# A change to a kernel

A Trainium2 kernel in raw Bass. Each change is traced through the code before it is run; then its result is given, and at the end why.

## The inputs

From the reference program:

~~~python
kernel_name = 'mk_macaron_d2_jaxref_r8_85de09'
~~~

The reference program's inputs, by name, type and shape:

~~~text
L0_attn_in_features: float32 [4, 512, 128]
L0_attn_q_proj_weight: float32 [128, 128]
L0_attn_k_proj_weight: float32 [128, 128]
L0_attn_v_proj_weight: float32 [128, 128]
L0_attn_o_proj_weight: float32 [128, 128]
L0_ffn_gate_w: float32 [16, 128]
L0_ffn_gate_bias: float32 [16]
L0_ffn_Wg: float32 [16, 64, 128]
L0_ffn_Wu: float32 [16, 64, 128]
L0_ffn_Wd: float32 [16, 128, 64]
L0_ffn_Ws_g: float32 [128, 128]
L0_ffn_Ws_u: float32 [128, 128]
L0_ffn_Ws_d: float32 [128, 128]
L1_attn_Wa: float32 [128, 128]
L1_attn_Wx: float32 [128, 128]
L1_attn_ba: float32 [128]
L1_attn_bx: float32 [128]
L1_attn_Lam: float32 [128]
L1_ffn_wg: float32 [128, 8]
L1_ffn_w1: float32 [8, 128, 512]
L1_ffn_b1: float32 [8, 512]
L1_ffn_w2: float32 [8, 512, 128]
L1_ffn_b2: float32 [8, 128]
~~~

## The kernel

This version passes the check below. Parts that the changes do not touch are left out, as marked.

~~~python
from contextlib import ExitStack
import concourse.bass as bass
from concourse import mybir
F32 = mybir.dt.float32
F32R = mybir.dt.float32r
BF16 = mybir.dt.bfloat16
U32 = mybir.dt.uint32
ALU = mybir.AluOpType
ACT = mybir.ActivationFunctionType
X = mybir.AxisListType.X
XY = mybir.AxisListType.XY
P = 128
B, S = 4, 512
TB = S // P
NT = B * TB
E0, I0, G0, TOPG, TOPK = 16, 64, 4, 2, 4
NH, DH = 16, 8
HG = NH // 4
E1, H1 = 8, 512
CAP = B * S // E1
HC = H1 // P
R_TOK, R_GATE, R_MEAN, R_RSTD, ROW = P, P + 1, P + 2, P + 3, P + 4
EPS = 1e-5
BIG = 1e30
C_ID, C_TRI, C_MASK, C_ME, C_MG, C_NI8, C_E256, C_CQ, C_CK, C_KB, C_TOK = 0, 128, 256, 384, 896, 928, 936, 944, 945, 946, 947
C_N = 963
W_UNIT = (0, 1024, 2048)
W_GATE = 2304
W_N = 2320
Q_OFF, K_OFF, V_OFF, O_OFF, A_OFF, X_OFF, G_OFF, PJ_N = 0, 512, 1024, 1152, 1280, 1408, 1536, 1544
V_LAM, V_BA, V_BX, V_B1 = 0, 1, 2, 3
ST_F0, ST_AT, ST_F1, ST_M0, ST_RG, ST_M1 = range(6)
Q_UNITS = ([(0, 0, 4, P)] + [(1, h, 2, 2 * P) for h in (0, 2)] + [(2, h, 1, 3 * P) for h in range(4)] +
           [(3, h, 1, 4 * P) for h in range(4)])
K_UNITS = ([(0, h, 1, 4 * P) for h in range(4)] + [(1, h, 1, 3 * P) for h in range(4)] +
           [(2, h, 2, 2 * P) for h in (0, 2)] + [(3, 0, 4, P)])
UN = len(K_UNITS)
K_LAST = [max(n for n, u in enumerate(K_UNITS) if u[0] == k) for k in range(TB)]
def build(nc, x_in, wup, wdn, proj, w1, w2, vecs, bias0, b2, consts, out):
    ctx = ExitStack()
    with ctx:
        def sb(name, shape, dt=F32):
            return ctx.enter_context(nc.sbuf_tensor(name, shape, dt))
        def sem(name):
            return ctx.enter_context(nc.semaphore(name))
        xs = sb("xs", [P, NT, ROW])
        xn = sb("xn", [P, NT, P])
        stats = sb("stats", [P, 2, TB, 6])
        veps = sb("veps", [P, 2, TB])
        mhalf = sb("mhalf", [P, TB])
        xh = [sb(f"xh{i}", [P, S], F32R) for i in range(3)]
        xl = [sb(f"xl{i}", [P, S], F32R) for i in range(3)]
        cst = sb("cst", [P, C_N])
        identb = sb("identb", [P, P], BF16)
        maskb = sb("maskb", [P, P], BF16)
        trib = sb("trib", [P, P], BF16)
        onesb = sb("onesb", [P, P], BF16)
        meb = sb("meb", [P, 512], BF16)
        mgb = sb("mgb", [P, 32], BF16)
        arena_f = sb("arena_f", [P, 8192])
        arena_r = sb("arena_r", [P, 8192], F32R)
        stage = arena_f[:, 0:4096]
        wuh = sb("wuh", [P, W_N], F32R)
        wul = sb("wul", [P, W_N], F32R)
        wds = sb("wds", [P, 9, P])
        pjh = sb("pjh", [P, PJ_N], F32R)
        pjl = sb("pjl", [P, PJ_N], F32R)
        w1h, w1l = arena_r[:, 0:4096], arena_r[:, 4096:8192]
        w2s = arena_f[:, 4096:8192].rearrange("p (c m) -> p c m", m=P)
        vec = sb("vec", [P, V_B1 + E1 * HC])
        b0s = sb("b0s", [P, E0])
        b2s = sb("b2s", [P, E1, P])
        sp_t = sb("sp_t", [P, 8])
        sil = sb("sil", [P, 2, 512])
        act = sb("act", [P, 3, 512])
        actT = sb("actT", [P, 2, 512])
        sig = sb("sig", [P, TB * E0])
        sfc = sb("sfc", [P, TB * E0])
        msk = sb("msk", [P, TB * E0])
        gt4 = sb("gt4", [P, 6, TB * G0 * 2])
        cmpg = sb("cmpg", [P, TB, G0, 2, G0], BF16)
        cmpe = sb("cmpe", [P, TB, E0, 2, E0], BF16)
        rank = sb("rank", [P, TB * E0])
        tsum = sb("tsum", [P, 3, TB])
        cw = sb("cw", [P, 2, TB, E0])
        qraw = [sb(f"qraw{i}", [P, S], F32R) for i in range(2)]
        qaug = [sb(f"qaug{i}", [P, S], F32R) for i in range(2)]
        qkh = sb("qkh", [P, S], F32R)
        krow = [sb(f"krow{i}", [P, S], F32R) for i in range(2)]
        kz = [arena_r[:, 2048 * i:2048 * i + 2048].rearrange("p (h s) -> p h s", h=4) for i in range(3)]
        va = [arena_f[:, 4096 + 2048 * i:6144 + 2048 * i].rearrange("p (t h c) -> p t h c", h=NH, c=32)
              for i in range(2)]
        mpad = [sb(f"mpad{i}", [P, TB, P]) for i in range(2)]
        pt = [arena_f[:, S * i:S * i + S] for i in range(8)]
        pair = sb("pair", [P, 2048])
        ots = [pair[:, S * i:S * i + S] for i in range(2)]
        orec = sb("orec", [P, TB, 4])
        oh_, ol_ = sb("oh_", [P, S], F32R), sb("ol_", [P, S], F32R)
        otok = [pair[:, 1024 + S * i:1024 + S * i + S].rearrange("p (t h c) -> p t h c", t=TB, h=NH) for i in range(2)]
        lg, ex, wt, we = (sb(n, [P, 2 * TB, E1]) for n in ("lg", "ex", "wt", "we"))
        t4 = sb("t4", [P, 7, 2 * TB])
        ohb = sb("ohb", [P, NT, E1], BF16)
        idx_s, idx_t = sb("idx_s", [P, NT], U32), sb("idx_t", [P, NT], U32)
        xd = sb("xd", [P, NT, ROW])
        xe = [sil[:, i, 0:CAP].rearrange("p (t d) -> p t d", d=P) for i in range(2)]
        dh, dl = ([x[i][:, 0:CAP] for i in range(2)] for x in (xh, xl))
        hT = [pair[:, 1024 * i:1024 * i + 1024].rearrange("p (c t) -> p c t", c=HC) for i in range(2)]
        eos = [act[:, i, 0:CAP].rearrange("p (t d) -> p t d", d=P) for i in range(2)]
        empty = sb("empty", [P, ROW])
        rr, ii = arena_f[:, 0:2048], arena_f[:, 2048:4096]
        xf = sb("xf", [P, B * S])
        aa = xn[:, :, :].rearrange("p t d -> p (t d)")
        c8, one = sb("c8", [P, 1]), sb("one", [P, 1])
        ps = ctx.enter_context(nc.psum_tensor("ps", [P, 8, 512], F32))
        GU = [ps[:, 2 * i:2 * i + 2, :] for i in range(2)]
        TRB = [ps[:, 4 + i, :] for i in range(2)]
        YB = ps[:, 6, :]
        MB = ps[:, 7, :]
        SL = [ps[:, i, :] for i in range(6)]
        disp = [nc.dram_tensor(f"disp{m}", (E1 * CAP, ROW), F32, kind="Internal").ap() for m in range(2)]
        x_mid = nc.dram_tensor("x_mid", (B * S, P), F32, kind="Internal").ap()
        tok_out = [x_mid, out]
        ident = cst[:, C_ID:C_ID + P]
        def bank(op):
            return MB if at[op] < first_rg or op[0] == "XT" else ps[:, 7 - (at[op] - first_rg) % 4, :]
        in_c, in_x, in_w, in_p, in_v = (sem(n) for n in ("in_c", "in_x", "in_w", "in_p", "in_v"))
        in_w1, in_w2, in_xr = sem("in_w1"), sem("in_w2"), sem("in_xr")
        zeroed = sem("zeroed")
        c_cast = sem("c_cast")
        presets = sem("presets")
        pool_own = sem("pool_own")
        w_hi, w_lo = sem("w_hi"), sem("w_lo")
        dve = sem("dve")
        ln_stat, ln_rstd, ln_xn = sem("ln_stat"), sem("ln_rstd"), sem("ln_xn")
        xt_hi, xt_lo = sem("xt_hi"), sem("xt_lo")
        misc, misc_free = sem("misc"), sem("misc_free")
        up_done, silu_done, mul_done, cw_done = sem("up_done"), sem("silu_done"), sem("mul_done"), sem("cw_done")
        tr_done, at_done, dn_done, y_read = sem("tr_done"), sem("at_done"), sem("dn_done"), sem("y_read")
        routed, sig_done = sem("routed"), sem("sig_done")
        p1_done, p2_done, pv_done = sem("p1_done"), sem("p2_done"), sem("pv_done")
        max_done, exp_done, tri_done, pv_read = sem("max_done"), sem("exp_done"), sem("tri_done"), sem("pv_read")
        kz_in = [sem(f"kz_in{i}") for i in range(3)]
        x_att = sem("x_att")
        o_hi, o_lo = sem("o_hi"), sem("o_lo")
        lg_sub, lg_exp = sem("lg_sub"), sem("lg_exp")
        oh_done, idx_done, scat = sem("oh_done"), sem("idx_done"), sem("scat")
        in_xd = [sem(f"in_xd{e}") for e in range(E1)]
        d_hi, up1, ha, hb, dn1, eo_done = (sem(n) for n in ("d_hi", "up1", "ha", "hb", "dn1", "eo_done"))
        eo_out = [sem(f"eo_out{i}") for i in range(2)]
        gat = [sem(f"gat{b}") for b in range(B)]
        eo_idx, xe_done, kept = sem("eo_idx"), sem("xe_done"), sem("kept")
        rg_mm, rg_sig, rg_a, rg_a2, rg_sq, rg_y = (sem(n) for n in ("rg_mm", "rg_sig", "rg_a", "rg_a2", "rg_sq", "rg_y"))
        lam_abs, lam_exp, lam_done = sem("lam_abs"), sem("lam_exp"), sem("lam_done")
        NG, NU, NF = B * HG, UN * B * HG, 3 * NT
        P_LAG, V_LAG = 14, 18
        STEPS = range(NU + V_LAG)
        side = {}
        def put(key, i, *op):
            side.setdefault((key, i), []).append(op)
        def front(key, i, st, b, steps):
            for n, name in steps:
                put(key, i + n, name, st, b)
        L0_FRONT = [(0, "S"), (2, "A"), (3, "T"), (5, "R"), (6, "r0"), (7, "r1"), (8, "r2"), (9, "r3"), (10, "r4")]
        L1_FRONT = [(0, "S"), (2, "A"), (3, "T"), (4, "R1"), (5, "m1"), (6, "C"), (7, "m2"), (7, "m3")]
        front("pre", 0, ST_F0, 0, L0_FRONT)
        for b in range(1, B):
            front("f0", 3 * TB * (b - 1), ST_F0, b, L0_FRONT)
        for i in range(-30, NU + V_LAG + 20):
            for name, every, shift, count in (("S", UN * HG, -30, B), ("A", UN * HG, -26, B), ("T", UN * HG, -23, B),
                                              ("V", UN * HG, -15, B), ("M", UN, P_LAG - 2, NG), ("Q", UN, -8, NG),
                                              ("K", UN, -6, NG), ("OT", UN, V_LAG + 12, NG),
                                              ("FT", UN * HG, V_LAG + 48, B), ("PO", UN * HG, V_LAG + 52, B)):
                n, rest = divmod(i - shift, every)
                if rest == 0 and 0 <= n < count:
                    if i < 0:
                        put("f0", NF + 2 + i // 2, name, ST_AT, n)
                    elif i < len(STEPS):
                        put("at", i, name, ST_AT, n)
                    else:
                        put("f1", (i - len(STEPS)) // 2, name, ST_AT, n)
        front("at", NU - 2, ST_F1, 0, L0_FRONT[:4] + [(6, "r0"), (7, "r1"), (8, "r2"), (9, "r3"), (10, "r4")])
        for b in range(1, B):
            front("f1", 3 * TB * (b - 1), ST_F1, b, L0_FRONT)
        for b in range(B - 1):
            front("f1", 3 * TB * b + 15, ST_M0, b, L1_FRONT)
        front("m0", 0, ST_M0, B - 1, L1_FRONT)
        RG_ORDER = ("S0 S1 A0 A1 S2 T0 T1 S3 G0 A2 A3 T2 G1 T3 G2 G3 I0 I1 I2 I3 E0 E1 E2 E3 H0 H1 Y0 H2 Y1 H3 "
                    "s0 s1 Y2 Y3 a0 a1 s2 t0 t1 s3 r0 a2 a3 m0 t2 c0 r2 n0 p0 m2 t3 c2 r3 n2 p2 m3 c3 n3 p3").split()
        NAMES = {"Y": "YT", "s": "S", "a": "A", "t": "T", "r": "R1", "m": "m1", "c": "C", "n": "m2", "p": "m3"}
        for i, (name, b) in enumerate(RG_ORDER):
            put("rg", i, NAMES.get(name, name), ST_M1 if name.islower() else ST_RG, int(b))
        def beside(key, i):
            return side.get((key, i), ())
        KEYS = [("pre", 11), ("f0", NF + 3), ("at", len(STEPS)), ("f1", NF + 3), ("m0", 8), ("rg", len(RG_ORDER)), ("m1", 0)]
        nmisc, plan_pe, slots, norms = [], [], [], []
        def use(*op):
            plan_pe.append(op)
            nmisc.append(op)
        for key, count in KEYS:
            for i in range(count):
                if key == "at" and i < NU:
                    slots.append(("P1", i))
                    plan_pe.append(("P1", 0, i))
                for op in beside(key, i):
                    if op[0] == "G":
                        plan_pe.append(op)
                    if op[0] == "S":
                        norms.append(op[1:])
                    if op[0] in ("T", "R", "R1", "C", "V", "Q", "K", "M", "OT", "FT", "PO", "YT"):
                        use(*op)
                if key in ("f0", "f1"):
                    if i < NF:
                        plan_pe.append(("up", int(key[1]), i))
                    if 2 <= i < NF + 2:
                        plan_pe.append(("tr", int(key[1]), i - 2))
                    if i >= 3:
                        plan_pe.append(("y", int(key[1]), i - 3))
                if key == "at":
                    if 0 <= i - P_LAG < NU:
                        slots.append(("P2", i - P_LAG))
                        plan_pe.append(("P2", 0, i - P_LAG))
                    g, n = divmod(i - V_LAG, UN)
                    if i >= V_LAG and n in K_LAST:
                        plan_pe.append(("PV", 0, TB * g + K_LAST.index(n)))
            if key in ("m0", "m1"):
                for e in range(-1, E1 + 1):
                    if e + 1 < E1:
                        use("XT", int(key[1]), e + 1)
                    if 0 <= e < E1:
                        plan_pe.append(("U1", int(key[1]), e))
                    if e >= 1:
                        plan_pe.append(("D1", int(key[1]), e - 1))
        at = {op: i for i, op in enumerate(nmisc)}
        first_rg = at["T", ST_RG, 0]
        ln = {op: i for i, op in enumerate(norms)}
        part = {op: 2 if op[0] == ST_M0 else op[1] % 2 for op in norms}
        C_CASTS = 5 + 2
        PRESETS = 1 + 1 + 2 + 2 + 1
        hi_at = {op: i for i, op in enumerate(op for op in nmisc if op[0] in "TQK")}
        block = ctx.enter_context(nc.Block())
        def tile(st, b, j):
            return xn[:, TB * b + j, :]
        def sum_unit(j):
            return TB * (j // UN) + K_UNITS[j % UN][0]
        def router_tiles(st, b):
            return slice(TB * b, TB * b + (2 * TB if (st, b) == (ST_M1, 0) else TB))
        def router_step(st, b):
            return b if st == ST_M0 else B + max(b - 1, 0)
        def norm_apply(engine, st, b):
            engine.wait_ge(ln_rstd, ln[st, b] + 1)
            for j in range(TB):
                x = xs[:, TB * b + j, :]
                ins = engine.tensor_scalar(tile(st, b, j), x[:, 0:P], x[:, R_MEAN:R_RSTD],
                                           x[:, R_RSTD:ROW], ALU.subtract, ALU.mult)
            ins.then_inc(ln_xn, 1)
        @block.sync
        def _(sp):
            xv = x_in.rearrange("(t p) d -> p t d", p=P)
            sp.dma_start(xs[:, 0:TB, 0:P], xv[:, 0:TB, :]).then_inc(in_x, 16)
            sp.dma_start(cst[:, :], consts).then_inc(in_c, 16)
            sp.dma_start(stage[:, 0:W_N], wup).then_inc(in_w, 16)
            sp.dma_start(b0s[:, :], bias0.partition_broadcast(P)).then_inc(in_v, 16)
            sp.dma_start(vec[:, :], vecs).then_inc(in_v, 16)
            sp.dma_start(wds[:, :, :], wdn).then_inc(in_p, 16)
            sp.dma_start(xs[:, TB:NT, 0:P], xv[:, TB:NT, :]).then_inc(in_xr, 16)
            sp.dma_start(b2s[:, :, :], b2.partition_broadcast(P)).then_inc(in_v, 16)
            sp.wait_ge(presets, PRESETS)
            for m in range(2):
                sp.dma_start(disp[m].rearrange("(t p) d -> p t d", p=P),
                             empty[:, :].unsqueeze(1).broadcast_to([P, NT, ROW])).then_inc(zeroed, 16)
            sp.wait_ge(w_lo, 1)
            sp.dma_start(stage[:, 0:PJ_N], proj).then_inc(in_w, 16)
            def key_rows(g):
                sp.wait_ge(misc_free, at["K", ST_AT, g] + 1)
                if g >= 3:
                    sp.wait_ge(p2_done, UN * (g - 2))
                for h in range(4):
                    r = slice(32 * h, 32 * h + 32)
                    sp.dma_start(kz[g % 3][r, h, :].bitcast(F32), krow[g % 2][r, :].bitcast(F32)).then_inc(kz_in[g % 3], 16)
            for g in range(NG):
                key_rows(g)
            sp.wait_ge(pv_done, TB * NG)
            sp.dma_start(stage, w1).then_inc(in_w1, 16)
            sp.dma_start(w2s, w2).then_inc(in_w2, 16)
            def by_token(dram, b):
                return dram[S * b:S * b + S, :].rearrange("(t p) d -> p t d", p=P)
            for m in range(2):
                for b in range(B):
                    if m == 0:
                        sp.wait_ge(y_read, NT + TB * (b + 1))
                    else:
                        sp.wait_ge(misc_free, at["YT", ST_RG, b] + 1)
                    sp.dma_start(by_token(tok_out[m], b), xs[:, TB * b:TB * b + TB, 0:P]).then_inc(kept, 16)
                for e in range(E1):
                    sp.wait_ge(scat, 16 * NT * (m + 1))
                    n = CAP // P
                    sp.dma_start(xd[:, n * e:n * e + n, :],
                                 disp[m][CAP * e:CAP * e + CAP, :].rearrange("(t p) d -> p t d", p=P)).then_inc(in_xd[e], 16)
                for i in range(2):
                    sp.wait_ge(eo_out[i], 16 * NT // 2 * (m + 1))
                if m == 0:
# ... lines 302 to 305 left out
        def _(pool):
# ... lines 307 to 310 left out
            def power(st, b):
                L = ln[st, b]
                pool.wait_ge(ln_stat, L + 1)
                pool.tensor_tensor(xs[:, TB * b:TB * b + TB, R_RSTD], veps[:, L % 2, :], mhalf[:, :],
                                   ALU.pow).then_inc(ln_rstd, 1)
            def square(b):
                sl = slice(S * b, S * b + S)
                pool.wait_ge(rg_a, b + 1)
                pool.tensor_tensor(rr[:, sl], aa[:, sl], aa[:, sl], ALU.mult).then_inc(rg_a2, 1)
            def weigh(s, i):
                t, k = divmod(i, 3)
                if k == 2:
                    return
                n = NF * s + i
                pool.wait_ge(mul_done, n + 1)
                pool.wait_ge(routed, B * s + t // TB + 1)
                a = act[:, n % 3, :].rearrange("p (e i) -> p e i", i=I0)
                c = cw[:, (t // TB) % 2, t % TB, 8 * k:8 * k + 8].unsqueeze(2).broadcast_to([P, 8, I0])
                pool.tensor_tensor(a, a, c, ALU.mult).then_inc(cw_done, 1)
            def diagonal(j):
                _, _, nh, w = K_UNITS[j % UN]
                pool.wait_ge(exp_done, j + 1)
                d = pt[j % 8][:, 0:nh * w].rearrange("p (h q) -> p h q", h=nh)[:, :, 0:P]
                pool.affine_select(out=d, in_=d, compare_op=ALU.is_ge, fill=0.0, base=0,
                                   pattern=[[0, nh], [1, P]], channel_multiplier=-1).then_inc(tri_done, 1)
            def dispatch(st, b):
                m = 0 if st == ST_M0 else 1
                pool.wait_ge(idx_done, router_step(st, b) + 1)
                if m == 0 and b == 0:
                    pool.wait_ge(zeroed, 32)
                tiles = router_tiles(st, b)
                for t in range(tiles.start, tiles.stop):
                    pool.indirect_dma_start(
                        out=disp[m], out_offset=bass.IndirectOffsetOnAxis(ap=idx_s[:, t:t + 1], axis=0),
                        in_=xs[:, t, :], in_offset=None,
                        bounds_check=E1 * CAP - 1, oob_is_err=False).then_inc(scat, 16)
            def collect(m):
                pool.wait_ge(kept, 16 * B * (m + 1))
                for e in range(E1):
                    pool.wait_ge(eo_done, E1 * m + e + 1)
                    pool.wait_ge(eo_idx, E1 * m + e + 1)
                    for t in range(CAP // P):
                        n = CAP // P * e + t
                        pool.indirect_dma_start(
                            out=tok_out[m], out_offset=bass.IndirectOffsetOnAxis(ap=idx_t[:, n:n + 1], axis=0),
                            in_=eos[e % 2][:, t, :], in_offset=None,
                            bounds_check=B * S - 1, oob_is_err=False).then_inc(eo_out[e % 2], 16)
            def besides(key, i):
                for name, st, b in beside(key, i):
                    if name == "S":
                        power(st, b)
                    if name == "A" and st in (ST_RG, ST_M1):
                        norm_apply(pool, st, b)
                    if name == "m3":
                        dispatch(st, b)
                    if name == "E":
                        square(b)
            for key, count in KEYS:
                for i in range(count):
                    besides(key, i)
                    if key in ("f0", "f1") and i < NF:
                        weigh(int(key[1]), i)
                    if key == "at" and 0 <= i - P_LAG < NU:
                        diagonal(i - P_LAG)
                if key == "pre":
                    pool.memset(arena_r[:, 0:6144].bitcast(F32), 0.0).then_inc(presets, 1)
# ... lines 377 to 386 left out
        def _(sc):
            def split_hi(dst, src, wait, value):
                sc.wait_ge(wait, value)
                sc.copy(dst, src).then_inc(w_hi, 1)
# ... lines 391 to 396 left out
            def hi(st, b):
                L = ln[st, b]
                sc.wait_ge(misc, at["T", st, b] + 1)
                rows_t = bank(("T", st, b))
                ins = sc.copy(xh[part[st, b]][:, :], rows_t)
                if st == ST_RG:
                    ins = sc.copy(xf[:, S * b:S * b + S], rows_t)
                ins.then_inc(xt_hi, 1)
            def scores(st, b):
                s = 0 if st == ST_F0 else 1
                sc.wait_ge(misc, at["R", st, b] + 1)
                if b or s:
                    sc.wait_ge(routed, B * s + b)
                sc.activation(sig[:, :], MB[:, 0:TB * E0], ACT.Sigmoid).then_inc(misc_free, 1)
            def silu(s, i):
                n = 3 * NT * s + i
                w = 512 if i % 3 < 2 else P
                sc.wait_ge(up_done, n + 1)
                if n >= 2:
                    sc.wait_ge(mul_done, n - 1)
                sc.activation(sil[:, n % 2, 0:w], GU[n % 2][:, 0, 0:w], ACT.Silu).then_inc(silu_done, 1)
            def evac(s, i):
                n = 3 * NT * s + i
                w = 512 if i % 3 < 2 else P
                sc.wait_ge(tr_done, n + 1)
                if n >= 2:
                    sc.wait_ge(dn_done, n - 1)
                sc.copy(actT[:, n % 2, 0:w], TRB[n % 2][:, 0:w]).then_inc(at_done, 1)
            def exp_unit(j):
                _, _, nh, w = K_UNITS[j % UN]
                k = slots.index(("P2", j))
                src = SL[k % 6].rearrange("p (h q) -> p h q", h=nh)[:, :, 0:w]
                sc.wait_ge(p2_done, j + 1)
                if j >= 8:
                    sc.wait_ge(pv_done, sum_unit(j - 8) + 1)
                sc.activation(pt[j % 8][:, 0:nh * w].rearrange("p (h q) -> p h q", h=nh), src, ACT.Exp,
                              scale=DH ** -0.5).then_inc(exp_done, 1)
            def besides(key, i):
                for name, st, n in beside(key, i):
# ... lines 436 to 440 left out
                    if name == "V":
# ... lines 442 to 444 left out
                        if n >= 2:
                            sc.wait_ge(pv_done, TB * HG * (n - 1))
                        sc.copy(va[n % 2][:, :, :, 0:DH],
                                MB.rearrange("p (t h c) -> p t h c", h=NH, c=DH)).then_inc(misc_free, 1)
                    if name == "Q":
                        sc.wait_ge(misc, at[op] + 1)
# ... lines 451 to 479 left out
            def sums(g):
                sc.wait_ge(pv_done, TB * g + TB)
                if g >= 2:
                    sc.wait_ge(misc, at["OT", ST_AT, g - 2] + 1)
                sc.copy(ots[g % 2], YB).then_inc(pv_read, 1)
            def moe(m):
                def relu(e):
                    n = E1 * m + e
                    sc.wait_ge(up1, n + 1)
                    if n >= 2:
                        sc.wait_ge(dn1, n - 1)
                    for c in range(2):
                        ins = sc.activation(hT[e % 2][:, c, :], GU[e % 2][:, 0, CAP * c:CAP * c + CAP], ACT.Relu,
                                            bias=vec[:, V_B1 + HC * e + c:V_B1 + HC * e + c + 1])
                    ins.then_inc(ha, 1)
                for e in range(-1, E1):
# ... lines 496 to 498 left out
                    if e >= 0:
                        relu(e)
            for key, count in KEYS:
                for i in range(count):
                    besides(key, i)
                    if key == "at" and i == 8:
# ... lines 505 to 516 left out
                    if key == "at":
                        if 0 <= i - P_LAG < NU:
                            exp_unit(i - P_LAG)
                        if i >= V_LAG and (i - V_LAG) % UN == UN - 1:
                            sums((i - V_LAG) // UN)
                if key in ("m0", "m1"):
                    moe(int(key[1]))
        @block.vector
        def _(v):
            steps = [0]
            def did(ins):
                steps[0] += 1
                ins.then_inc(dve, 1)
            def settle():
                v.wait_ge(dve, steps[0])
            def link(ins):
                did(ins)
                settle()
            v.memset(one[:, :], 1.0).then_inc(c_cast, 1)
            v.wait_ge(in_c, 16)
            v.tensor_copy(xs[:, :, R_TOK], cst[:, C_TOK:C_TOK + NT]).then_inc(c_cast, 1)
            def split_lo(dst, src, high, count):
                v.wait_ge(w_hi, count)
                v.tensor_tensor(dst, src, high.bitcast(F32), ALU.subtract).then_inc(w_lo, 1)
            def norm_stats(st, b):
                L = ln[st, b]
                for j in range(TB):
                    did(v.bn_stats(stats[:, L % 2, j, :], xs[:, TB * b + j, 0:P]))
                settle()
                for j in range(TB):
                    did(v.bn_aggr(xs[:, TB * b + j, R_MEAN:ROW], stats[:, L % 2, j, :]))
                settle()
                if L >= 2:
                    v.wait_ge(ln_rstd, L - 1)
                v.tensor_scalar(veps[:, L % 2, :], xs[:, TB * b:TB * b + TB, R_RSTD], EPS, None, ALU.add).then_inc(ln_stat, 1)
            def half_in(st, b):
                L = ln[st, b]
                v.wait_ge(ln_xn, L + 1)
                sl = slice(TB * b, TB * b + TB)
                did(v.scalar_tensor_tensor(xs[:, sl, 0:P], xn[:, sl, :], 0.5, xs[:, sl, 0:P], ALU.mult, ALU.add))
            def lo(st, b):
                L = ln[st, b]
                v.wait_ge(xt_hi, hi_at["T", st, b] + 1)
                v.tensor_tensor(xl[part[st, b]][:, :], bank(("T", st, b)), xh[part[st, b]][:, :].bitcast(F32),
                                ALU.subtract).then_inc(misc_free, 1)
            def compare(cmp, vals, n, groups):
                other = vals.unsqueeze(2).broadcast_to([P, groups, n, n])
                own = vals.unsqueeze(3).broadcast_to([P, groups, n, n])
                did(v.tensor_tensor(cmp[:, :, :, 0, :], other, own, ALU.is_gt))
                did(v.tensor_tensor(cmp[:, :, :, 1, :], other, own, ALU.is_ge))
            def tally(cmp, n, mask, dst, groups):
                flat = cmp.rearrange("p t e a f -> p t (e a f)")
                link(v.tensor_tensor(flat, flat, mask.unsqueeze(1).broadcast_to([P, groups, 2 * n * n]), ALU.mult))
                did(v.tensor_reduce(dst, cmp.rearrange("p t e a f -> p (t e) (a f)"), X, ALU.add))
            def rank_of(cmp, vals, n, mask, dst, groups):
                compare(cmp, vals, n, groups)
                settle()
                tally(cmp, n, mask, dst, groups)
                settle()
# ... lines 576 to 582 left out
            def group_scores(st, b):
                v.wait_ge(misc_free, at["R", st, b] + 1)
                link(v.tensor_tensor(sf.rearrange("p (t e) -> p t e", e=E0), sig[:, :].rearrange("p (t e) -> p t e", e=E0),
                                     b0s[:, :].unsqueeze(1).broadcast_to([P, TB, E0]), ALU.add))
                did(v.tensor_tensor(mx, q[:, :, 0:2], q[:, :, 2:4], ALU.max))
                link(v.tensor_tensor(mn, q[:, :, 0:2], q[:, :, 2:4], ALU.min))
                did(v.tensor_tensor(t1, mx[:, :, 0], mx[:, :, 1], ALU.max))
                did(v.tensor_tensor(t2, mx[:, :, 0], mx[:, :, 1], ALU.min))
                link(v.tensor_tensor(t3, mn[:, :, 0], mn[:, :, 1], ALU.max))
                link(v.tensor_tensor(t2, t2, t3, ALU.max))
                did(v.tensor_tensor(gs, t1, t2, ALU.add))
            def group_mask():
                settle()
                rank_of(cmpg, gs.rearrange("p (t g) -> p t g", g=G0), G0, mgb[:, :], grk, TB)
                link(v.tensor_scalar(gmk, grk, float(TOPG), None, ALU.is_lt))
                did(v.tensor_scalar(t1, gmk, -1.0, BIG, ALU.add, ALU.mult))
                link(v.tensor_tensor(mq, q, gmk.unsqueeze(2).broadcast_to([P, ng, 4]), ALU.mult))
                did(v.tensor_tensor(mq, mq, t1.unsqueeze(2).broadcast_to([P, ng, 4]), ALU.add))
            def weights(st, b):
                nb = (0 if st == ST_F0 else B) + b
                settle()
                link(v.scalar_tensor_tensor(rank[:, :], rank[:, :], float(TOPK), sig[:, :], ALU.is_lt, ALU.mult))
                link(v.tensor_reduce(tsum[:, 0, :], r3, X, ALU.add))
                link(v.tensor_scalar(tsum[:, 1, :], tsum[:, 0, :], 1e-20, None, ALU.add))
                link(v.reciprocal(tsum[:, 2, :], tsum[:, 1, :]))
                if nb >= 2:
                    v.wait_ge(cw_done, 2 * TB * (nb - 1))
                v.scalar_tensor_tensor(cw[:, b % 2, :, :], r3, 2.5, tsum[:, 2, :].unsqueeze(2).broadcast_to([P, TB, E0]),
                                       ALU.mult, ALU.mult).then_inc(routed, 1)
            def mul(s, i):
                n = 3 * NT * s + i
                w = 512 if i % 3 < 2 else P
                v.wait_ge(silu_done, n + 1)
                if n >= 3:
                    v.wait_ge(tr_done, n - 2)
                v.tensor_tensor(act[:, n % 3, 0:w], sil[:, n % 2, 0:w], GU[n % 2][:, 1, 0:w], ALU.mult).then_inc(mul_done, 1)
            def add_y(s, t):
                v.wait_ge(dn_done, 3 * NT * s + 3 * t + 3)
                v.scalar_tensor_tensor(xs[:, t, 0:P], YB[:, 0:P], 0.5, xs[:, t, 0:P], ALU.mult, ALU.add).then_inc(y_read, 1)
            def max_unit(i):
                g, n = divmod(i, UN)
                q, h0, nh, w = Q_UNITS[n]
                src = SL[slots.index(("P1", i)) % 6].rearrange("p (h k) -> p h k", h=nh)[:, :, 0:w]
                v.wait_ge(p1_done, i + 1)
                if n == 0 and g >= 2:
                    v.wait_ge(misc, at["M", ST_AT, g - 2] + 1)
                dst = mpad[g % 2][:, q, :].rearrange("p (h c) -> p h c", h=4)[:, h0:h0 + nh, 24]
                v.tensor_reduce(dst, src, X, ALU.max, negate=True).then_inc(max_done, 1)
            def rows(name, g, dst, column):
                v.wait_ge(xt_hi, hi_at[name, ST_AT, g] + 1)
                v.scalar_tensor_tensor(dst, qkh[:, :].bitcast(F32), cst[:, column:column + 1], MB,
                                       ALU.mult, ALU.add).then_inc(misc_free, 1)
            def besides(key, i):
                for name, st, n in beside(key, i):
# ... lines 637 to 666 left out
                    if name == "M":
                        v.wait_ge(misc, at[op] + 1)
                        if n >= 2:
                            v.wait_ge(p2_done, UN * (n - 1))
                        v.tensor_tensor(qaug[n % 2][:, :], qraw[n % 2][:, :].bitcast(F32), MB,
                                        ALU.add).then_inc(misc_free, 1)
                    if name == "Q":
                        if n >= 2:
                            v.wait_ge(p1_done, UN * (n - 1))
                        rows("Q", n, qraw[n % 2][:, :], C_CQ)
                    if name == "K":
                        if n >= 2:
                            v.wait_ge(kz_in[(n - 2) % 3], 64 * ((n - 2) // 3 + 1))
                        rows("K", n, krow[n % 2][:, :], C_CK)
                    if name == "OT":
                        v.wait_ge(misc, at[op] + 1)
                        if n % HG == 0 and n >= 2 * HG:
                            v.wait_ge(misc, at["FT", ST_AT, n // HG - 2] + 1)
                        o = MB.rearrange("p (t h c) -> p t h c", t=TB, c=32)
                        link(v.reciprocal(orec[:, :, :], o[:, :, :, DH]))
                        hg = n % HG
                        v.tensor_tensor(otok[(n // HG) % 2][:, :, 4 * hg:4 * hg + 4, :], o[:, :, :, 0:DH],
                                        orec[:, :, :].unsqueeze(3).broadcast_to([P, TB, 4, DH]),
                                        ALU.mult).then_inc(misc_free, 1)
                    if name == "FT":
                        v.wait_ge(o_hi, n + 1)
                        v.tensor_tensor(ol_[:, :], MB, oh_[:, :].bitcast(F32), ALU.subtract).then_inc(misc_free, 1)
                    if name in ("PO", "YT"):
                        v.wait_ge(misc, at[op] + 1)
                        sl = slice(TB * n, TB * n + TB)
                        v.tensor_tensor(xs[:, sl, 0:P], xs[:, sl, 0:P], bank(op).rearrange("p (t d) -> p t d", d=P),
                                        ALU.add).then_inc(misc_free, 1)
                    if name == "I":
                        sl = slice(S * n, S * n + S)
# ... lines 701 to 709 left out
            def settle_xs(st, b):
                if st == ST_AT:
                    v.wait_ge(y_read, TB * (b + 1))
                if st == ST_F1:
                    v.wait_ge(misc_free, at["PO", ST_AT, b] + 1)
                if st == ST_M0:
                    v.wait_ge(y_read, NT + TB * (b + 1))
                if st == ST_RG:
                    v.wait_ge(gat[b], 16)
                if st == ST_M1:
                    v.wait_ge(misc_free, at["YT", ST_RG, b] + 1)
            t_mx, t_sm, t_wm, t_pos, t_base, t_slot, t_off = (t4[:, n, :] for n in range(7))
            def router(st, b):
                bl = router_tiles(st, b)
                w = bl.stop - bl.start
                return bl, w, [P, w, E1], lambda x: x[:, 0:w].unsqueeze(2).broadcast_to([P, w, E1])
            def first_choice(st, b):
# ... lines 727 to 731 left out
                v.wait_ge(lg_sub, router_step(st, b) + 1)
                v.engine_nop().then_inc(misc_free, 1)
                ni = cst[:, C_NI8:C_NI8 + E1].unsqueeze(1).broadcast_to(wide)
                link(v.scalar_tensor_tensor(wt[:, 0:w, :], lg[:, 0:w, :], 0.0, ni, ALU.is_ge, ALU.mult))
# ... lines 736 to 741 left out
            def gates(st, b):
                bl, w, wide, each = router(st, b)
                v.wait_ge(lg_exp, router_step(st, b) + 1)
                link(v.tensor_reduce(t_sm[:, 0:w], ex[:, 0:w, :], X, ALU.add))
                link(v.reciprocal(t_sm[:, 0:w], t_sm[:, 0:w]))
                did(v.tensor_scalar(xs[:, bl, R_GATE], t_sm[:, 0:w], 0.5, None, ALU.mult))
            def positions(st, b):
                bl, w, wide, each = router(st, b)
                v.wait_ge(misc, at["C", st, b] + 1)
                before = bank(("C", st, b))[:, 0:w * E1].rearrange("p (t e) -> p t e", e=E1)
                link(v.tensor_tensor(wt[:, 0:w, :], before, ohb[:, bl, :], ALU.mult))
                v.engine_nop().then_inc(misc_free, 1)
                link(v.tensor_reduce(t_pos[:, 0:w], wt[:, 0:w, :], X, ALU.add))
                did(v.tensor_tensor(t_slot[:, 0:w], t_pos[:, 0:w], t_base[:, 0:w], ALU.add))
                link(v.tensor_scalar(t_off[:, 0:w], t_pos[:, 0:w], float(CAP), 2.0 * E1 * CAP, ALU.is_ge, ALU.mult))
                v.tensor_tensor(idx_s[:, bl], t_off[:, 0:w], t_slot[:, 0:w], ALU.add).then_inc(idx_done, 1)
            def moe(m):
                def relu(e):
                    n = E1 * m + e
                    v.wait_ge(up1, n + 1)
                    if n >= 2:
                        v.wait_ge(dn1, n - 1)
                    for c in range(2, HC):
                        ins = v.tensor_scalar(hT[e % 2][:, c, :], GU[e % 2][:, 1, CAP * (c - 2):CAP * (c - 1)],
                                              vec[:, V_B1 + HC * e + c:V_B1 + HC * e + c + 1], 0.0, ALU.add, ALU.max)
                    ins.then_inc(hb, 1)
                def result(e):
                    n = E1 * m + e
                    v.wait_ge(dn1, n + 1)
                    if n >= 2:
                        v.wait_ge(eo_out[e % 2], 32 * (n // 2))
                    for t in range(CAP // P):
                        x = xd[:, CAP // P * e + t, :]
                        ins = v.scalar_tensor_tensor(eos[e % 2][:, t, :], TRB[e % 2][:, P * t:P * t + P],
                                                     x[:, R_GATE:R_MEAN], x[:, 0:P], ALU.mult, ALU.add)
                    ins.then_inc(eo_done, 1)
# ... lines 778 to 793 left out
                for e in range(-1, E1 + 2):
                    if e + 1 < E1:
                        v.wait_ge(d_hi, E1 * m + e + 2)
                        v.tensor_tensor(dl[(e + 1) % 2][:, :], MB[:, 0:CAP], dh[(e + 1) % 2][:, :].bitcast(F32),
                                        ALU.subtract).then_inc(misc_free, 1)
                    if e + 2 < E1:
                        rows_in(e + 2)
# ... lines 801 to 807 left out
            def magnitude():
                v.wait_ge(in_v, 48)
                link(v.tensor_scalar(neg, lam, -1.0, None, ALU.mult))
                v.tensor_tensor(mag, lam, neg, ALU.max).then_inc(lam_abs, 1)
# ... lines 812 to 826 left out
            besides("pre", 2)
            besides("pre", 3)
            split_lo(wul[:, :], stage[:, 0:W_N], wuh[:, :], 1)
            magnitude()
            v.wait_ge(c_cast, C_CASTS)
            for i in range(4, 11):
                besides("pre", i)
            for key, count in KEYS[1:]:
                for i in range(count):
                    if key == "at" and i < NU:
                        max_unit(i)
                    besides(key, i)
                    if key == "f0" and i == 11:
                        split_lo(pjl[:, :], stage[:, 0:PJ_N], pjh[:, :], 2)
                    if key == "f1" and i in (21, 24, 27, 30):
                        n = i // 3 - 7
                        c = slice(1024 * n, 1024 * n + 1024)
                        split_lo(w1l[:, c], stage[:, c], w1h[:, c], 3 + n)
                    if key in ("f0", "f1"):
                        if i < NF:
                            mul(int(key[1]), i)
                        if i >= 3 and i % 3 == 2:
                            settle()
                            add_y(int(key[1]), i // 3 - 1)
                    if key == "at" and i == 16:
                        softplus()
                if key in ("m0", "m1"):
                    moe(int(key[1]))
        @block.tensor
        def _(pe):
            def three(dst, ah, al, bh, bl, start=True, stop=True):
                pe.matmul(dst, ah, bh, start=start, stop=False)
                pe.matmul(dst, al, bh, start=False, stop=False)
                return pe.matmul(dst, ah, bl, start=False, stop=stop)
            def free_bank(op):
                k = at[op]
                if k == first_rg:
                    pe.wait_ge(eo_done, E1)
                if k >= first_rg + 4 and op[0] != "XT":
                    pe.wait_ge(misc_free, k - 3)
                elif k:
                    pe.wait_ge(misc_free, k)
            def T(st, b):
                L = ln[st, b]
                free_bank(("T", st, b))
                pe.wait_ge(ln_xn, L + 1)
                for j in range(TB):
                    ins = pe.transpose(bank(("T", st, b))[:, P * j:P * j + P], tile(st, b, j), ident)
                ins.then_inc(misc, 1)
            def R(st, b):
                L = ln[st, b]
                free_bank(("R", st, b))
                for j in range(TB):
                    sl = slice(P * j, P * j + P)
                    ins = three(MB[:, E0 * j:E0 * j + E0], xh[part[st, b]][:, sl], xl[part[st, b]][:, sl],
                                wuh[:, W_GATE:W_N], wul[:, W_GATE:W_N])
                ins.then_inc(misc, 1)
            def up(s, i):
                st = ST_F1 if s else ST_F0
                n = 3 * NT * s + i
                t, k = divmod(i, 3)
                b, j = divmod(t, TB)
                L = ln[st, b]
                w = 512 if k < 2 else P
                sl = slice(P * j, P * j + P)
                if n >= 2:
                    pe.wait_ge(mul_done, n - 1)
                if s == 1 and i < 2:
                    pe.wait_ge(max_done, NU)
                    pe.wait_ge(exp_done, NU)
                for h in range(2):
                    c = slice(W_UNIT[k] + w * h, W_UNIT[k] + w * h + w)
                    ins = three(GU[n % 2][:, h, 0:w], xh[part[st, b]][:, sl], xl[part[st, b]][:, sl], wuh[:, c], wul[:, c])
                ins.then_inc(up_done, 1)
            def tr(s, i):
                n = 3 * NT * s + i
                k = i % 3
                t = i // 3
                if k < 2:
                    pe.wait_ge(cw_done, 2 * NT * s + 2 * t + k + 1)
                else:
                    pe.wait_ge(mul_done, n + 1)
                if n >= 2:
                    pe.wait_ge(at_done, n - 1)
                for c in range(4 if k < 2 else 1):
                    ins = pe.transpose(TRB[n % 2][:, P * c:P * c + P], act[:, n % 3, P * c:P * c + P], ident)
                ins.then_inc(tr_done, 1)
            def y(s, i):
                n = 3 * NT * s + i
                t, k = divmod(i, 3)
                pe.wait_ge(at_done, n + 1)
                if k == 0 and NT * s + t:
                    pe.wait_ge(y_read, NT * s + t)
                if k == 0 and s == 1 and t == 0:
                    pe.wait_ge(pv_read, NG)
                for c in range(4 if k < 2 else 1):
                    ins = pe.matmul(YB[:, 0:P], actT[:, n % 2, P * c:P * c + P], wds[:, 4 * k + c, :],
                                    start=(k == 0 and c == 0), stop=(k == 2))
                ins.then_inc(dn_done, 1)
            def V(st, b):
                free_bank(("V", st, b))
                for j in range(TB):
                    sl = slice(P * j, P * j + P)
                    ins = three(MB[:, sl], xh[part[st, b]][:, sl], xl[part[st, b]][:, sl], pjh[:, V_OFF:V_OFF + P], pjl[:, V_OFF:V_OFF + P])
                ins.then_inc(misc, 1)
            def QK(name, st, g):
                b = g // HG
                free_bank((name, st, g))
                o = (Q_OFF if name == "Q" else K_OFF) + P * (g % HG)
                three(MB, pjh[:, o:o + P], pjl[:, o:o + P], xh[part[st, b]][:, :], xl[part[st, b]][:, :]).then_inc(misc, 1)
            def M(st, g):
                free_bank(("M", st, g))
                pe.wait_ge(max_done, UN * (g + 1))
                for q in range(TB):
                    ins = pe.transpose(MB[:, P * q:P * q + P], mpad[g % 2][:, q, :], ident)
                ins.then_inc(misc, 1)
            def slot(op):
                k = slots.index(op)
                if k >= 6:
                    name, n = slots[k - 6]
                    pe.wait_ge(max_done if name == "P1" else exp_done, n + 1)
                return SL[k % 6]
            def P1(_, i):
                g, n = divmod(i, UN)
                q, h0, nh, w = Q_UNITS[n]
                if i == 0:
                    pe.wait_ge(mul_done, NF)
                    pe.wait_ge(at_done, NF)
                    pe.wait_ge(y_read, NT)
                if n == 0:
                    pe.wait_ge(misc_free, at["K", ST_AT, g] + 1)
                    pe.wait_ge(kz_in[g % 3], 64 * (g // 3 + 1))
                dst = slot(("P1", i))
                step = S // nh
                for h in range(nh):
                    o = step * h
                    pe.matmul(dst[:, o:o + w], qraw[g % 2][:, P * q:P * q + P], kz[g % 3][:, h0 + h, 0:w],
                              start=True, stop=False)
                    ins = pe.matmul(dst[:, o + w - P:o + w], identb[:, :], maskb[:, :], start=False, stop=True)
                ins.then_inc(p1_done, 1)
            def P2(_, i):
                g, n = divmod(i, UN)
                k, h0, nh, w = K_UNITS[n]
                if n == 0:
                    pe.wait_ge(misc_free, at["M", ST_AT, g] + 1)
                dst = slot(("P2", i))
                step = S // nh
                for h in range(nh):
                    ins = pe.matmul(dst[:, step * h:step * h + w], kz[g % 3][:, h0 + h, P * k:P * k + P],
                                    qaug[g % 2][:, S - w:S], start=True, stop=True)
                ins.then_inc(p2_done, 1)
            def PV(_, i):
                g, k = divmod(i, TB)
                b, hg = divmod(g, HG)
                w = S - P * k
                if k == 0 and g:
                    pe.wait_ge(pv_read, g)
                if k == 0 and hg == 0:
                    pe.wait_ge(misc_free, at["V", ST_AT, b] + 1)
                pe.wait_ge(tri_done, UN * g + K_LAST[k] + 1)
                for n, (tile_, h0, nh, _) in enumerate(K_UNITS):
                    for h in range(nh if tile_ == k else 0):
                        r = 32 * (h0 + h)
                        ins = pe.matmul(YB[r:r + 32, P * k:S], va[b % 2][:, k, 4 * hg + h0 + h, :],
                                        pt[(UN * g + n) % 8][:, w * h:w * h + w], start=(k == 0), stop=(k == TB - 1),
                                        tile_position=(0, r))
                ins.then_inc(pv_done, 1)
            def OT(st, g):
                free_bank(("OT", st, g))
                pe.wait_ge(pv_read, g + 1)
                for q in range(TB):
                    ins = pe.transpose(MB[:, P * q:P * q + P], ots[g % 2][:, P * q:P * q + P], ident)
                ins.then_inc(misc, 1)
            def FT(st, b):
                free_bank(("FT", st, b))
                for q in range(TB):
                    ins = pe.transpose(MB[:, P * q:P * q + P],
                                       otok[b % 2][:, q, :, :].rearrange("p h c -> p (h c)"), ident)
                ins.then_inc(misc, 1)
            def PO(st, b):
                free_bank(("PO", st, b))
                o = slice(O_OFF, O_OFF + P)
                for j in range(TB):
                    sl = slice(P * j, P * j + P)
                    ins = three(MB[:, sl], oh_[:, sl], ol_[:, sl], pjh[:, o], pjl[:, o])
                ins.then_inc(misc, 1)
            def R1(st, b):
                L = ln[st, b]
                free_bank(("R1", st, b))
                tiles = router_tiles(st, b)
                pe.wait_ge(misc_free, at["T", st, tiles.stop // TB - 1] + 1)
                for t in range(tiles.start, tiles.stop):
                    n = part[st, t // TB]
                    sl = slice(P * (t % TB), P * (t % TB) + P)
                    o = E1 * (t - tiles.start)
                    ins = three(bank(("R1", st, b))[:, o:o + E1], xh[n][:, sl], xl[n][:, sl],
                                pjh[:, G_OFF:G_OFF + E1], pjl[:, G_OFF:G_OFF + E1])
                ins.then_inc(misc, 1)
            def C(st, b):
                free_bank(("C", st, b))
                pe.wait_ge(oh_done, router_step(st, b) + 1)
                tiles = router_tiles(st, b)
                w = tiles.stop - tiles.start
                sums = bank(("C", st, b))
                pe.matmul(sums[:, 0:w * E1], trib[:, :], ohb[:, tiles, :].rearrange("p t e -> p (t e)"),
                          start=True, stop=False)
                for t in range(tiles.stop - 1):
                    first = max(t + 1 - tiles.start, 0)
                    ins = pe.matmul(sums[:, first * E1:w * E1], onesb[:, :],
                                    ohb[:, t, :].unsqueeze(1).broadcast_to([P, w - first, E1]),
                                    start=False, stop=(t == tiles.stop - 2))
                ins.then_inc(misc, 1)
            def XT(m, e):
                free_bank(("XT", m, e))
                pe.wait_ge(xe_done, E1 * m + e + 1)
                for t in range(CAP // P):
                    ins = pe.transpose(MB[:, P * t:P * t + P], xe[e % 2][:, t, :], ident)
                ins.then_inc(misc, 1)
            def U1(m, e):
                n = E1 * m + e
                pe.wait_ge(misc_free, at["XT", m, e] + 1)
                if n >= 2:
                    pe.wait_ge(ha, n - 1)
                    pe.wait_ge(hb, n - 1)
                if n == 0:
                    pe.wait_ge(w_lo, 6)
                for c in range(HC):
                    o = slice(H1 * e + P * c, H1 * e + P * c + P)
                    ins = three(GU[e % 2][:, c // 2, CAP * (c % 2):CAP * (c % 2) + CAP], w1h[:, o], w1l[:, o],
                                dh[e % 2][:, :], dl[e % 2][:, :])
                ins.then_inc(up1, 1)
            def D1(m, e):
                n = E1 * m + e
                pe.wait_ge(ha, n + 1)
                pe.wait_ge(hb, n + 1)
                if n >= 2:
                    pe.wait_ge(eo_done, n - 1)
                if n == 0:
                    pe.wait_ge(in_w2, 16)
                for t in range(CAP // P):
                    for c in range(HC):
                        ins = pe.matmul(TRB[e % 2][:, P * t:P * t + P], hT[e % 2][:, c, P * t:P * t + P],
                                        w2s[:, HC * e + c, :], start=(c == 0), stop=(c == HC - 1))
                ins.then_inc(dn1, 1)
            def G(st, b):
                pe.wait_ge(misc_free, at["T", ST_RG, b] + 1)
                if b >= 2:
                    pe.wait_ge(rg_sig, b - 1)
                for k, o in ((0, A_OFF), (1, X_OFF)):
                    ins = three(GU[b % 2][:, k, :], pjh[:, o:o + P], pjl[:, o:o + P], xh[part[st, b]][:, :], xl[part[st, b]][:, :])
                ins.then_inc(rg_mm, 1)
            def YT(st, b):
                free_bank(("YT", ST_RG, b))
                pe.wait_ge(rg_y, b + 1)
                for j in range(TB):
                    c = S * b + P * j
                    ins = pe.transpose(bank(("YT", st, b))[:, P * j:P * j + P], rr[:, c:c + P], ident)
                ins.then_inc(misc, 1)
            pe.wait_ge(in_c, 16)
            STEP = {"T": T, "R": R, "up": up, "tr": tr, "y": y, "V": V, "M": M, "P1": P1, "P2": P2, "PV": PV, "OT": OT,
                    "FT": FT, "PO": PO, "R1": R1, "C": C, "XT": XT, "U1": U1, "D1": D1, "G": G, "YT": YT}
# ... lines 1088 to 1106 left out
    for n, at in ((E0, C_ME), (G0, C_MG)):
# ... lines 1108 to 1118 left out
def kernel(**inputs):
# ... lines 1120 to 1129 left out
    def heads(w):
        w = w.T.reshape(P, NH, 1, DH)
        return np.concatenate([w, w, w, np.zeros_like(w)], 2).reshape(P, NH * 32)
# ... lines 1133 to 1143 left out
    for name, v in laid.items():
        v = np.ascontiguousarray(v)
        arrays[f"in_{name}"] = v
        args.append(nc.dram_tensor(f"in_{name}", v.shape, mybir.dt.from_np(v.dtype), kind="ExternalInput").ap())
    out = nc.dram_tensor("out_x", (B * S, P), F32, kind="ExternalOutput").ap()
# ... lines 1149 to 1152 left out
~~~

## The check

Each version is built for the chip and then run in the instruction-level simulator with its race detector on. The run must end, and the outputs must be finite and agree with the reference within bounds. A version can fail by a data race, a semaphore race, a deadlock, NaN or inf, wrong values, a read of memory that it has not written, or a refusal by the build. The simulator fills memory that was never written with NaN and refuses most reads of bytes that still belong to an earlier tile. The race detector takes semaphore waits and drains, with what follows from them, as order. Queue order serves between TensorE's matmuls and transposes, except in the row-tile case below; on another engine it does not order a compute instruction's write after an earlier compute instruction's read, whatever the distance. It also counts as data races, when nothing orders them, two engines on one PSUM bank and 32-partition quadrant, reads included; two matmuls from different row tiles of one tiling mode into one bank and quadrant; and two Pool instructions in which different Q7 cores both read or both write the same 16 partitions, the cores being counted from each operand's start partition. A wait on an engine's compute instruction covers its earlier compute instructions. Most reads of SBUF or PSUM bytes last written under another tensor's name are refused, padding included.

## Change 1, to the kernel above

~~~diff
--- before.py
+++ after.py
@@ -166,9 +166,9 @@
         for b in range(1, B):
             front("f0", 3 * TB * (b - 1), ST_F0, b, L0_FRONT)
         for i in range(-30, NU + V_LAG + 20):
-            for name, every, shift, count in (("S", UN * HG, -30, B), ("A", UN * HG, -26, B), ("T", UN * HG, -23, B),
-                                              ("V", UN * HG, -15, B), ("M", UN, P_LAG - 2, NG), ("Q", UN, -8, NG),
-                                              ("K", UN, -6, NG), ("OT", UN, V_LAG + 12, NG),
+            for name, every, shift, count in (("S", UN * HG, -30, B), ("A", UN * HG, -27, B), ("T", UN * HG, -23, B),
+                                              ("V", UN * HG, -15, B), ("M", UN, P_LAG - 2, NG), ("Q", UN, -6, NG),
+                                              ("K", UN, -9, NG), ("OT", UN, V_LAG + 12, NG),
                                               ("FT", UN * HG, V_LAG + 48, B), ("PO", UN * HG, V_LAG + 52, B)):
                 n, rest = divmod(i - shift, every)
                 if rest == 0 and 0 <= n < count:
@@ -954,7 +954,7 @@
                     pe.wait_ge(at_done, NF)
                     pe.wait_ge(y_read, NT)
                 if n == 0:
-                    pe.wait_ge(misc_free, at["K", ST_AT, g] + 1)
+                    pe.wait_ge(misc_free, at["Q", ST_AT, g] + 1)
                     pe.wait_ge(kz_in[g % 3], 64 * (g // 3 + 1))
                 dst = slot(("P1", i))
                 step = S // nh
~~~

### Trace

1. Diff by hunk. Hunk 1, schedule table: "A" of `ST_AT` moves from shift -26 to -27 (vector norm, `xn`, `ln_xn`). "Q" moves from -8 to -6 (`qraw`, `qkh`, `MB`, `misc`, `misc_free`). "K" moves from -6 to -9 (`krow`, `kz`, `kz_in`), so K now precedes Q. Hunk 2, `P1`: the wait on `misc_free` names Q instead of K.

2. Numbers: UN = 11, NG = 16, NU = 176, NF = 48, 44 steps per batch. For g = 0, K goes to f0 slot 50 + (-9//2) = 45 and Q to 50 - 3 = 47. V stays at 42 and T at 38. For g = 1, K is at step 2 and Q at 5; for g = 8, 79 and 82; for g = 15, 156 and 159. Every placement lies in range.

3. Does P1 still have its operands? Each misc op passes `free_bank`, where `pe.wait_ge(misc_free, k)` in this region requires every earlier op to be freed. So `misc_free >= at[Q]+1` means Q is freed, and K with it, since `at[K] < at[Q]`. `kz` arrival stays under `kz_in[g % 3] >= 64 * (g // 3 + 1)`. P1 of group g starts at step 11g, and Q is issued at 11g-6. The old K target would have missed Q; the new one covers it.

4. Could indices in `hi_at` or `at` disagree with the order on some engine? Both derive from `nmisc`, built from the same `side` lists that the engines walk. K before Q changes both alike. Part of the scalar Q/K code is left out; the printed Q wait uses `at[op]`, and vector uses `hi_at[name, ...]`.

5. `qkh` is a single buffer. Does Q's scalar copy overwrite it while K's rows are read? Scalar waits `misc` of Q, PE issued Q only after `misc_free` counted K, and that increment is on the vector instruction that reads `qkh`. The chain is complete, and it holds for `MB` too.

6. `qraw[n % 2]` is overwritten at 11n-6. P1 of group n-2 ends at step 11n-12, and vector waits `p1_done >= 11(n-1)`. The other reader is vector M of n-2, at 11n-10. The queue is no order for this write after read, but Q's `xt_hi` follows `misc`, which follows `misc_free` with M counted. For n = 2: M of 0 at step 12, Q of 2 at 16. Ordered.

7. `krow[n % 2]` is overwritten at 11n-9. Vector waits `kz_in[(n-2) % 3]` at 64 * ((n-2)//3 + 1), the full count of four DMAs. Can a later group meet this wait? Group n+1 shares the semaphore, but its `key_rows` needs K of n+1, which comes after K of n. No.

8. Does the earlier K risk overwriting `kz`, or a cycle? `key_rows(g)` waits `p2_done >= 11(g-2)`, all of group g-3, whose P1 reads precede on PE. For g = 3 the last P2 is j = 10 at step 24; K of 3 is also at step 24. Sync alone waits there, and P1 of 33 needs `kz_in` only at step 33, while P2 of 10 is already ahead in PE order. Vector's own K wait at step 24 is for group 1, which has no `p2_done` condition. In general vector at 11n-9 needs key rows of n-2, needing P2 of group n-5, ended at step 11n-31. No cycle.

9. `xh`/`xl` life: `part` is b%2. T of batch 2 writes part 0 at step 65; the last reader of batch 0 is now Q of g = 3 at 27. T of F1 batch 0 is at 177; the last part 0 reader in attention is Q of 11 at 115. F1 batch 1 comes in f1, after Q of 15 at 159. PE order and `misc` cover these.

10. A of `ST_AT`: slot 36 for b = 0 (S at 35, T at 38), then step 17 (S at 14, T at 21). Is `power` reachable on Pool? At slot 35 it follows `weigh(34)`, which needs `mul_done` 35, posted by vector's `mul(34)`, and `routed` 3. At step 14 it precedes `diagonal(0)`; at 58 it follows `diagonal(43)`, whose P2 is on PE at step 57 and needs only vector work of earlier steps. `ln_rstd` arrives. The norm order is unchanged, so `ln_xn` still counts correctly. Part of vector `besides` is left out, but the tile written was read by F0's T, whose `xt_hi` vector has already waited for, and after it by vector's own `half_in`, which is counted with `did` and which the `settle()` in `norm_stats` covers.

11. Same-slot meetings: residues mod 11 are K 2, Q 5, A 6, M 1, OT 8, V 7, T 10, FT 0, PO 4; K and Q meet no other misc op. The riskiest new access is P1 reading `qraw` just after a later Q; `at["Q", ST_AT, g] + 1` closes it. No fault stands, and the forecast is a pass.

Verdict before the run: it passes the check (chance of passing: 94 in 100).

### Result

The version passed the check.

## Why change 1 passed

A near version failed with a data race:

~~~text
RaceCondition: Single-core race (core 0)
READ(qraw1) without proper synchronization with prior op WRITE(qraw1) which is DVE instruction #254, but this READ is only synchronized with DVE instructions through #253.
Prior Instruction I-3063 : DVE TensorScalarPtr wait:S[xt_hi]>=9 out=[dt.float32r@qraw1_set:[[512, 128], [1, 512]]] in=[dt.float32@qkh_set:[[512, 128], [1, 512]], dt.float32@cst_set+944:[[963, 128], [1, 1]], dt.float32@ps_set+3584:[[4096, 128], [1, 512]]] op0=AluOpType.mult reverse0=False op1=AluOpType.add reverse1=False apply_transpose=False is_tensor_scalar_addr=False is_scalar_tensor_tensor=True is_tensor_tensor_scan=False negate_second_output=False  update:S[misc_free]++1
[cut]
~~~

From that version to this one:

~~~diff
--- before.py
+++ after.py
@@ -955,5 +955,5 @@
                     pe.wait_ge(y_read, NT)
                 if n == 0:
-                    pe.wait_ge(misc_free, at["K", ST_AT, g] + 1)
+                    pe.wait_ge(misc_free, at["Q", ST_AT, g] + 1)
                     pe.wait_ge(kz_in[g % 3], 64 * (g // 3 + 1))
                 dst = slot(("P1", i))
~~~

The most fragile point is the first `P1` of a group, which reads `qraw[g % 2]`. With Q at shift -6 and K at -9, K of a group is freed before Q. A wait on K therefore no longer covers vector's write of `qraw`. `pe.wait_ge(misc_free, at["Q", ST_AT, g] + 1)` does. It covers K too, since `free_bank` lets PE issue Q only after K's increment.

The near version waited on K. Its message names the `qraw1` write with `wait:S[xt_hi]>=9`. In the order T0 to T3 of F0, T of `ST_AT` batch 0, K0, Q0, K1, Q1, Q1 has `hi_at` 8, so this is Q of group 1. P1 of unit 11 gets from `slot` only `max_done` 6, from `max_unit(5)`. Vector runs that just before Q1 at step 5, so it is likely DVE #253, with Q1 as #254. Group 0 is also covered by `pe.wait_ge(y_read, NT)`, which vector posts after Q0.

The deciding rule is from the check: only waits and what follows from them order two engines. The Trainium skill's overview likewise says engines synchronize only through semaphores.

On a chip. No chip run of this version is shown, and a pass in the simulator leaves that open.

The trace in hindsight. The forecast was right. Step 3 decided it: it placed K before Q and found that "The old K target would have missed Q", which the near run confirms. Recounted: g = 1 has K at step 2 and Q at 5; step 6's `qraw` reuse, M of 0 at 12 and Q of 2 at 16, holds; step 8's group n-5 and step 11n-31 hold. Steps 4 and 10 rest partly on left-out `besides` lines. The pass settles those doubts and the deadlock question for the simulator only.

To carry over. When two producers on one counting semaphore swap places, check that each consumer that needs both waits on whichever is now later, and test a group after the first, because start-up waits such as `y_read` can cover group 0.
